# DLRM tower kernel: first hot table split into two halves, index load moved to the sync queue, and PSUM turn schedule rearranged across the tiles

A Trainium2 kernel in raw Bass, reviewed for correctness before it was run.

## The reference

~~~python
import numpy as np
import jax
import jax.numpy as jnp
def _softmax(x, axis=-1):
    return jax.nn.softmax(x, axis=axis)
def _gelu(x):
    return jax.nn.gelu(x, approximate=True)
def _silu(x):
    return jax.nn.silu(x)
def _sigmoid(x):
    return jax.nn.sigmoid(x)
def _layernorm(x, axis=-1, eps=1e-05):
    m = jnp.mean(x, axis=axis, keepdims=True)
    v = jnp.var(x, axis=axis, keepdims=True)
    return (x - m) / jnp.sqrt(v + eps)
def _scatter_add(tgt, idx, src, axis=0):
    return tgt.at[idx].add(src)
def _segment_sum(src, seg, n):
    return jax.ops.segment_sum(src, seg, n)
kernel_name = 'mk_dlrm_tower_d1_rec_r8_4ba464'
def setup_inputs(seed: int=0):
    np.random.seed(seed)
    _w = jnp.asarray
    def _rec_inputs():
        import jax
        import jax.numpy as jnp
        _tk = jax.random.key(seed)
        ids = jnp.stack([jax.random.randint(jax.random.fold_in(_tk, 200 + f), (512,), 0, v, jnp.int32) for f, v in enumerate([125000, 1000, 1250, 1250, 1250, 1000, 1250, 1000, 1250, 1000, 12500, 12500, 1000, 12500, 1250, 1250, 12500, 12500, 1000, 1250, 12500, 1250, 12500, 12500, 1000, 1000])], axis=1)
        tbl_0 = 0.05 * jax.random.normal(jax.random.fold_in(_tk, 500 + 0), (125000, 128), jnp.float32)
        tbl_1 = 0.05 * jax.random.normal(jax.random.fold_in(_tk, 500 + 1), (1000, 128), jnp.float32)
        tbl_2 = 0.05 * jax.random.normal(jax.random.fold_in(_tk, 500 + 2), (1250, 128), jnp.float32)
        tbl_3 = 0.05 * jax.random.normal(jax.random.fold_in(_tk, 500 + 3), (1250, 128), jnp.float32)
        tbl_4 = 0.05 * jax.random.normal(jax.random.fold_in(_tk, 500 + 4), (1250, 128), jnp.float32)
        tbl_5 = 0.05 * jax.random.normal(jax.random.fold_in(_tk, 500 + 5), (1000, 128), jnp.float32)
        tbl_6 = 0.05 * jax.random.normal(jax.random.fold_in(_tk, 500 + 6), (1250, 128), jnp.float32)
        tbl_7 = 0.05 * jax.random.normal(jax.random.fold_in(_tk, 500 + 7), (1000, 128), jnp.float32)
        tbl_8 = 0.05 * jax.random.normal(jax.random.fold_in(_tk, 500 + 8), (1250, 128), jnp.float32)
        tbl_9 = 0.05 * jax.random.normal(jax.random.fold_in(_tk, 500 + 9), (1000, 128), jnp.float32)
        tbl_10 = 0.05 * jax.random.normal(jax.random.fold_in(_tk, 500 + 10), (12500, 128), jnp.float32)
        tbl_11 = 0.05 * jax.random.normal(jax.random.fold_in(_tk, 500 + 11), (12500, 128), jnp.float32)
        tbl_12 = 0.05 * jax.random.normal(jax.random.fold_in(_tk, 500 + 12), (1000, 128), jnp.float32)
        tbl_13 = 0.05 * jax.random.normal(jax.random.fold_in(_tk, 500 + 13), (12500, 128), jnp.float32)
        tbl_14 = 0.05 * jax.random.normal(jax.random.fold_in(_tk, 500 + 14), (1250, 128), jnp.float32)
        tbl_15 = 0.05 * jax.random.normal(jax.random.fold_in(_tk, 500 + 15), (1250, 128), jnp.float32)
        tbl_16 = 0.05 * jax.random.normal(jax.random.fold_in(_tk, 500 + 16), (12500, 128), jnp.float32)
        tbl_17 = 0.05 * jax.random.normal(jax.random.fold_in(_tk, 500 + 17), (12500, 128), jnp.float32)
        tbl_18 = 0.05 * jax.random.normal(jax.random.fold_in(_tk, 500 + 18), (1000, 128), jnp.float32)
        tbl_19 = 0.05 * jax.random.normal(jax.random.fold_in(_tk, 500 + 19), (1250, 128), jnp.float32)
        tbl_20 = 0.05 * jax.random.normal(jax.random.fold_in(_tk, 500 + 20), (12500, 128), jnp.float32)
        tbl_21 = 0.05 * jax.random.normal(jax.random.fold_in(_tk, 500 + 21), (1250, 128), jnp.float32)
        tbl_22 = 0.05 * jax.random.normal(jax.random.fold_in(_tk, 500 + 22), (12500, 128), jnp.float32)
        tbl_23 = 0.05 * jax.random.normal(jax.random.fold_in(_tk, 500 + 23), (12500, 128), jnp.float32)
        tbl_24 = 0.05 * jax.random.normal(jax.random.fold_in(_tk, 500 + 24), (1000, 128), jnp.float32)
        tbl_25 = 0.05 * jax.random.normal(jax.random.fold_in(_tk, 500 + 25), (1000, 128), jnp.float32)
        _rk = jax.random.fold_in(_tk, 7)
        r_dense_x = -0.000514642 + 1.00011 * jax.random.normal(jax.random.fold_in(_rk, 101), (512, 128), jnp.float32)
        W_top1 = 0.0456912 * jax.random.normal(jax.random.fold_in(_tk, 801), (479, 512), jnp.float32)
        W_top2 = 0.0441942 * jax.random.normal(jax.random.fold_in(_tk, 802), (512, 256), jnp.float32)
        W_top3 = 0.0625 * jax.random.normal(jax.random.fold_in(_tk, 803), (256, 1), jnp.float32)
        b_top1 = jnp.zeros((512,), jnp.float32)
        b_top2 = jnp.zeros((256,), jnp.float32)
        return (r_dense_x, ids, tbl_0, tbl_1, tbl_2, tbl_3, tbl_4, tbl_5, tbl_6, tbl_7, tbl_8, tbl_9, tbl_10, tbl_11, tbl_12, tbl_13, tbl_14, tbl_15, tbl_16, tbl_17, tbl_18, tbl_19, tbl_20, tbl_21, tbl_22, tbl_23, tbl_24, tbl_25, W_top1, b_top1, W_top2, b_top2, W_top3)
    r_dense_x, ids, tbl_0, tbl_1, tbl_2, tbl_3, tbl_4, tbl_5, tbl_6, tbl_7, tbl_8, tbl_9, tbl_10, tbl_11, tbl_12, tbl_13, tbl_14, tbl_15, tbl_16, tbl_17, tbl_18, tbl_19, tbl_20, tbl_21, tbl_22, tbl_23, tbl_24, tbl_25, W_top1, b_top1, W_top2, b_top2, W_top3 = _rec_inputs()
    def _L0_rec_setup():
        import jax, jax.numpy as jnp
        import numpy as np
        F = 26
        D = 128
        B = 2048
        _TRIU_I, _TRIU_J = np.triu_indices(F + 1, k=1)
        _TRIU_I = jnp.asarray(_TRIU_I)
        _TRIU_J = jnp.asarray(_TRIU_J)
        key = jax.random.key(seed)
        k1, k2 = jax.random.split(key)
        sparse_x = jax.random.normal(k1, (B, F, D), dtype=jnp.float32)
        dense_x = jax.random.normal(k2, (B, D), dtype=jnp.float32)
        return {'sparse_x': sparse_x, 'dense_x': dense_x}
    _L0_rec_all = _L0_rec_setup()
    _L0_rec_in = {k: v for k, v in _L0_rec_all.items() if k in ()}
    del _L0_rec_all
    return {'r_dense_x': r_dense_x, 'ids': ids, 'tbl_0': tbl_0, 'tbl_1': tbl_1, 'tbl_2': tbl_2, 'tbl_3': tbl_3, 'tbl_4': tbl_4, 'tbl_5': tbl_5, 'tbl_6': tbl_6, 'tbl_7': tbl_7, 'tbl_8': tbl_8, 'tbl_9': tbl_9, 'tbl_10': tbl_10, 'tbl_11': tbl_11, 'tbl_12': tbl_12, 'tbl_13': tbl_13, 'tbl_14': tbl_14, 'tbl_15': tbl_15, 'tbl_16': tbl_16, 'tbl_17': tbl_17, 'tbl_18': tbl_18, 'tbl_19': tbl_19, 'tbl_20': tbl_20, 'tbl_21': tbl_21, 'tbl_22': tbl_22, 'tbl_23': tbl_23, 'tbl_24': tbl_24, 'tbl_25': tbl_25, 'W_top1': W_top1, 'b_top1': b_top1, 'W_top2': W_top2, 'b_top2': b_top2, 'W_top3': W_top3}
def reference(r_dense_x, ids, tbl_0, tbl_1, tbl_2, tbl_3, tbl_4, tbl_5, tbl_6, tbl_7, tbl_8, tbl_9, tbl_10, tbl_11, tbl_12, tbl_13, tbl_14, tbl_15, tbl_16, tbl_17, tbl_18, tbl_19, tbl_20, tbl_21, tbl_22, tbl_23, tbl_24, tbl_25, W_top1, b_top1, W_top2, b_top2, W_top3):
    import jax
    import jax.numpy as jnp
    def _L0_rec_ref(sparse_x, dense_x):
        import jax, jax.numpy as jnp
        import numpy as np
        F = 26
        D = 128
        B = 2048
        _TRIU_I, _TRIU_J = np.triu_indices(F + 1, k=1)
        _TRIU_I = jnp.asarray(_TRIU_I)
        _TRIU_J = jnp.asarray(_TRIU_J)
        combined = jnp.concatenate([sparse_x, dense_x[:, None, :]], axis=1)
        interact = jnp.einsum('bfd,bgd->bfg', combined, combined)
        return interact[:, _TRIU_I, _TRIU_J]
    e = jnp.stack([tbl_0[ids[:, 0]], tbl_1[ids[:, 1]], tbl_2[ids[:, 2]], tbl_3[ids[:, 3]], tbl_4[ids[:, 4]], tbl_5[ids[:, 5]], tbl_6[ids[:, 6]], tbl_7[ids[:, 7]], tbl_8[ids[:, 8]], tbl_9[ids[:, 9]], tbl_10[ids[:, 10]], tbl_11[ids[:, 11]], tbl_12[ids[:, 12]], tbl_13[ids[:, 13]], tbl_14[ids[:, 14]], tbl_15[ids[:, 15]], tbl_16[ids[:, 16]], tbl_17[ids[:, 17]], tbl_18[ids[:, 18]], tbl_19[ids[:, 19]], tbl_20[ids[:, 20]], tbl_21[ids[:, 21]], tbl_22[ids[:, 22]], tbl_23[ids[:, 23]], tbl_24[ids[:, 24]], tbl_25[ids[:, 25]]], axis=1)
    z = _L0_rec_ref(e, r_dense_x)
    z = z.reshape(z.shape[0], -1)
    h = jnp.concatenate([z, r_dense_x], axis=1)
    h = jnp.maximum(h @ W_top1 + b_top1, 0.0)
    h = jnp.maximum(h @ W_top2 + b_top2, 0.0)
    y = h @ W_top3
    return y
_drawn_inputs = setup_inputs
def setup_inputs(seed=0):
    import zlib
    import numpy as np
    out = dict(_drawn_inputs(seed))
    spreads = {'b_top1': (0.0, 0.1), 'b_top2': (0.0, 0.1)}
    factors = {}
    for name, (base, spread) in spreads.items():
        noise = np.random.default_rng([zlib.crc32(name.encode()), seed]).standard_normal(out[name].shape)
        drawn = base * np.exp(spread * noise) if base else spread * noise
        out[name] = jnp.asarray(drawn.astype(out[name].dtype))
    for name, factor in factors.items():
        out[name] = (out[name] * factor).astype(out[name].dtype)
    return out
~~~

## The kernel before

This version passed the check below.

~~~python
from contextlib import ExitStack
import concourse.bass as bass
from concourse import mybir
F32 = mybir.dt.float32
F16 = mybir.dt.float16
BF16 = mybir.dt.bfloat16
U32 = mybir.dt.uint32
I32 = mybir.dt.int32
I16 = mybir.dt.int16
ALU = mybir.AluOpType
ACT = mybir.ActivationFunctionType
P = 128
BATCH = 512
D = 128
TILES = BATCH // P
NTAB = 26
NVEC = NTAB + 1
SLOTS = 32
FIRST = 7
FEW = [(a, g) for g in range(FIRST) for a in range(g)]
QUAD = 4
NCOL = NVEC - FIRST
PART_COLS = NCOL // 4
BATCH_AT = [0, 48, 96, P]
BATCHES = len(BATCH_AT) - 1
SPARE = SLOTS - NVEC
FEW_PER_CHUNK = 4 * SPARE
FEW_CHUNKS = -(-len(FEW) // FEW_PER_CHUNK)
FEW_COLS = (FEW_CHUNKS - 1) * P + SLOTS
FEW_PARTS = 3
FEW_GO = len(FEW) // FEW_PARTS
ALONE = 3
assert len(FEW) == FEW_PARTS * FEW_GO and FEW_CHUNKS == 2 and len(FEW) - FEW_PER_CHUNK <= SPARE
GRAM_ROWS = SLOTS * (QUAD - 1) + NVEC
H1, H2 = 512, 256
HC1 = H1 // P
BANK = 512
WARM_UP = 8
RING = 3
HOT = [1, 5, 7, 9, 12, 18, 24]
HOT_ROWS = 1000
HOT_PARTS = 125
CHUNKS = HOT_ROWS // HOT_PARTS
PADDED_ROWS = P * CHUNKS
COLD = [f for f in range(NTAB) if f not in HOT]
GROUP_SIZES = [3, 4, 4, 4, 2, 1, 1]
LATE_HOT = 25
ROW_GROUP = 5
IDS_A_LOAD = 32
ROWS_FIRST = 64
LATE_TILE = 2
SLOT_FIELD = [NTAB] + COLD + HOT
LOOKUPS = HOT + [LATE_HOT]
assert COLD[-1] == LATE_HOT
TURNED = 1 + len(COLD)
GROUPS = [list(range(1 + sum(GROUP_SIZES[:g]), 1 + sum(GROUP_SIZES[:g + 1]))) for g in range(len(GROUP_SIZES))]
assert GROUPS[-1] == [TURNED - 1] and GROUPS[ROW_GROUP] == [TURNED - 2]
NG = len(GROUPS)
def groups_of(t):
    return NG if t < LATE_TILE else NG - 1
FEW_AFTER = 2
TURNS_AFTER = [[[1], [2, 3], [4, 5], [6]], [[1, 2], [3, 4], [5], []], [[1, 2], [3], [5], [4]]]
ORDER = [None, range(NG), range(NG - 1), [0] + [g for after in TURNS_AFTER[2] for g in after]]
EARLY_TURNS = [[], [0], [1], [2, 3], [4, 5, 6], []]
def build(nc, x, x_t, ids, row_ids, hot_ids_in, hot_tables, tables, w1_pairs, w1_dense, b1, w2, b2, w3, out):
    n_hot = len(HOT)
    n_look = len(LOOKUPS)
    assert all(t.shape[0] == PADDED_ROWS for t in hot_tables)
    with ExitStack() as ctx:
        def sb(name, shape, dt):
            return ctx.enter_context(nc.sbuf_tensor(name, shape, dt))
        def psum(name, shape, dt=F32):
            return ctx.enter_context(nc.psum_tensor(name, shape, dt))
        def sem(name):
            return ctx.enter_context(nc.semaphore(name))
        idx = sb("idx", [P, TILES, NTAB], U32)
        rows = sb("rows", [P, TILES, TURNED, D], F32)
        ident = sb("ident", [P, P], F32)
        XT = sb("XT", [P, BATCH, SLOTS], F32)
        denseT = sb("denseT", [P, BATCH], F32)
        few = sb("few", [P, TILES, FEW_COLS], F32)
        few_prod = sb("few_prod", [P, 2, D], F32)
        PAIRS = sb("PAIRS", [P, PART_COLS, BATCH], F32)
        W1P = sb("W1P", [P, PART_COLS, H1], F32)
        W1D = sb("W1D", [P, H1], F32)
        W2 = sb("W2", [P, HC1, H2], F32)
        W3 = sb("W3", [P, H2], F32)
        B1 = sb("B1", [P, HC1], F32)
        B2 = sb("B2", [P, H2], F32)
        h1 = sb("h1", [P, HC1, P], F32)
        h2 = sb("h2", [P, H2], F32)
        h2_prod = sb("h2_prod", [P, H2], F32)
        y = sb("y", [P, TILES], F32)
        hot_tab = [sb(f"hot_tab{i}", [P, CHUNKS * D], F32) for i in range(RING)]
        hot_rest = [sb(f"hot_rest{i}", [P, CHUNKS * D], F32) for i in range(2)]
        hot_low = [sb(f"hot_low{i}", [P, CHUNKS * D], BF16) for i in range(2)]
        hot_ids = sb("hot_ids", [P, n_look, BATCH], I16)
        onehot = [sb(f"onehot{i}", [P, CHUNKS, BATCH], BF16) for i in range(2)]
        first_row_i = sb("first_row_i", [P, 1], I32)
        first_row = sb("first_row", [P, 1], F32)
        turn_ps = [psum(f"turn_ps{i}", [P, BANK]) for i in range(2)]
        gram_ps = psum("gram_ps", [P, 4, BANK])
        h1_ps = psum("h1_ps", [P, HC1, P])
        h2_ps = psum("h2_ps", [P, BANK])
        idx_in = sem("idx_in")
        dense_in = sem("dense_in")
        dense_t_in = sem("dense_t_in")
        dense_placed = sem("dense_placed")
        w1_in = sem("w1_in")
        w2_in = sem("w2_in")
        bias_in = sem("bias_in")
        w3_in = sem("w3_in")
        hot_in = [sem(f"hot_in{i}") for i in range(RING)]
        ids_first_in = sem("ids_first_in")
        ids_next_in = sem("ids_next_in")
        ids_rest_in = sem("ids_rest_in")
        rows_fetched = sem("rows_fetched")
        gathered = [sem(f"gathered{g}") for g in range(NG)]
        ident_zero = sem("ident_zero")
        ident_ready = sem("ident_ready")
        iota_ready = sem("iota_ready")
        first_row_ready = sem("first_row_ready")
        padding_clear = sem("padding_clear")
        few_cleared = sem("few_cleared")
        rest_ready = sem("rest_ready")
        low_ready = sem("low_ready")
        onehot_ready = sem("onehot_ready")
        turned = sem("turned")
        turn_read = {"act": sem("turn_read_act"), "dve": sem("turn_read_dve")}
        gram_ready = sem("gram_ready")
        few_step = sem("few_step")
        pairs_zero = sem("pairs_zero")
        pairs_act = sem("pairs_act")
        pairs_dve = sem("pairs_dve")
        h1_sum = sem("h1_sum")
        h1_ready = sem("h1_ready")
        h2_sum = sem("h2_sum")
        h2_biased = sem("h2_biased")
        h1_ready_dve = sem("h1_ready_dve")
        y_ready = sem("y_ready")
        stored = sem("stored")
        block = ctx.enter_context(nc.Block())
        last_hot = ("hot", n_hot - 1, 1, TILES)
        late_hot = ("hot", n_hot, LATE_TILE, TILES)
        fills = []
        for n in range(n_hot - 1):
            fills += [("hot", n, 0, TILES)] + [("turn", 0, g) for g in EARLY_TURNS[n]]
        fills.append(("hot", n_hot - 1, 0, 1))
        n_first = len(fills)
        fills.append(("turn", 1, 0))
        for t in range(TILES):
            fills.append(("few", t))
            if t == 0:
                fills.append(last_hot)
            if t < TILES - 1:
                fills += [("turn", t + 1, g) for g in ORDER[t + 1] if t or g]
            if t == LATE_TILE - 1:
                fills.append(late_hot)
        fill_no = {item: i for i, item in enumerate(fills)}
        reader = ["act" if i < n_first or item in (last_hot, late_hot) or (item[0] == "turn" and item[2] % 2 == 0) else "dve"
                  for i, item in enumerate(fills)]
        few_bank = {t: turn_ps[fill_no[("few", t)] % 2] for t in range(TILES)}
        other_bank = turn_ps[1 - fill_no[("few", TILES - 1)] % 2]
        def fill_bank(i):
            early = [turn_ps[0][:], turn_ps[1][:], gram_ps[:, 0, :], gram_ps[:, 1, :]]
            return early[i % 4] if i < n_first else turn_ps[i % 2][:]
        def bank_before(i):
            if i < n_first:
                return i - 4
            return max([j for j in range(n_first) if j % 4 == i % 2], default=-1) if i - 2 < n_first else i - 2
        def wait_emptied(eng, upto):
            for who in ("act", "dve"):
                count = reader[:upto + 1].count(who)
                if count:
                    eng.wait_ge(turn_read[who], count)
        def fills_for_tile(t):
            return max(i for i, item in enumerate(fills)
                       if (item[2] <= t < item[3] if item[0] == "hot" else item[0] == "turn" and item[1] == t))
        def hot_done(n):
            return max(i for i, item in enumerate(fills) if item[:2] == ("hot", n)) + 1
        def gather_count(g):
            return len(GROUPS[g])
        def load_hot(eng, n):
            if n >= RING:
                eng.wait_ge(turned, hot_done(n - RING))
            eng.dma_start(hot_tab[n % RING][:], hot_tables[n].rearrange("(p c) d -> p (c d)", c=CHUNKS)) \
                .then_inc(hot_in[n % RING], 16)
        @block.sync
        def _(sp):
            def fetch_rows(lo, hi):
                s = GROUPS[ROW_GROUP][0]
                table = tables[SLOT_FIELD[s]]
                for a in range(lo, hi, IDS_A_LOAD):
                    _, picked = nc.values_load_multi_w_load_instructions(
                        row_ids[0:1, a:a + IDS_A_LOAD], engines=[mybir.EngineType.SP], min_val=0,
                        max_val=table.shape[0] - 1,
                        skip_runtime_bounds_check_because="the lookup's ids are rows of their table by definition")
                    for k, row in enumerate(picked):
                        sp.dma_start(rows[a + k:a + k + 1, TILES - 1, s, :], table[bass.ds(row, 1), :]) \
                            .then_inc(rows_fetched, 16)
            load_hot(sp, 0)
            sp.dma_start(hot_ids[:, 1:3, :], hot_ids_in[:, 1:3, :]).then_inc(ids_next_in, 16)
            load_hot(sp, 1)
            sp.dma_start(rows[:, :, 0, :], x.rearrange("(p t) d -> p t d", t=TILES)).then_inc(dense_in, 16)
            sp.dma_start(hot_ids[:, 3:n_look, :], hot_ids_in[:, 3:n_look, :]).then_inc(ids_rest_in, 16)
            sp.dma_start(denseT[:], x_t).then_inc(dense_t_in, 16)
            load_hot(sp, 2)
            fetch_rows(0, ROWS_FIRST)
            sp.dma_start(W1P[:], w1_pairs).then_inc(w1_in, 16)
            sp.dma_start(W1D[:], w1_dense).then_inc(w1_in, 16)
            sp.dma_start(B1[:], b1).then_inc(bias_in, 16)
            sp.dma_start(B2[:], b2).then_inc(w3_in, 16)
            sp.dma_start(W2[:], w2.rearrange("(c p) n -> p c n", p=P)).then_inc(w2_in, 16)
            sp.dma_start(W3[:], w3).then_inc(w3_in, 16)
            fetch_rows(ROWS_FIRST, P)
            sp.wait_ge(y_ready, TILES)
            sp.dma_start(out.rearrange("(p t) o -> p (t o)", t=TILES), y[:]).then_inc(stored, 16)
            sp.wait_ge(stored, 16)
        @block.gpsimd
        def _(pool):
            pool.wait_ge(ident_zero, 1)
            pool.affine_select(out=ident[:], in_=ident[:], compare_op=ALU.not_equal, fill=1.0, base=0,
                               pattern=[[-1, P]], channel_multiplier=1).then_inc(ident_ready, 1)
            pool.iota(first_row_i[:], pattern=[[1, 1]], base=0, channel_multiplier=-CHUNKS).then_inc(iota_ready, 1)
            nc.gpsimd.memset(few[:], 0.0).then_inc(few_cleared, 1)
            pool.wait_ge(idx_in, 16)
            for t in range(TILES):
                for g in range(groups_of(t)):
                    if t == TILES - 1 and g == ROW_GROUP:
                        continue
                    if t:
                        pool.wait_ge(gathered[g], 16 * gather_count(g) * t)
                    for s in GROUPS[g]:
                        f = SLOT_FIELD[s]
                        pool.indirect_dma_start(
                            rows[:, t, s, :], None, tables[f],
                            bass.IndirectOffsetOnAxis(ap=idx[:, t, f:f + 1], axis=0)) \
                            .then_inc(gathered[g], 16)
        def empty_bank(eng, copy, i):
            eng.wait_ge(turned, i + 1)
            ps = fill_bank(i)
            item = fills[i]
            if item[0] == "hot":
                _, n, a, b = item
                slot = TURNED + n if n < n_hot else TURNED - 1
                copy(XT[:, a * P:b * P, slot], ps[:, 0:(b - a) * P]).then_inc(turn_read[reader[i]], 1)
                return
            _, t, g = item
            s0, n = GROUPS[g][0], len(GROUPS[g])
            here = slice(t * P, (t + 1) * P)
            copy(XT[:, here, s0:s0 + n],
                 ps[:, 0:n * P].rearrange("d (f s) -> d s f", f=n)).then_inc(turn_read[reader[i]], 1)
        def h1_out(t, n):
            if t == TILES - 1:
                return [h1_ps[:, 0, :], gram_ps[:, 2, 0:P], other_bank[:, 0:P], few_bank[t][:, 0:P]][n]
            return h1_ps[:, n, :]
        def move_pairs(eng, copy, t, i, quads, done):
            eng.wait_ge(gram_ready, BATCHES * t + i + 1)
            fours = (BATCH_AT[i + 1] - BATCH_AT[i]) // (2 * QUAD)
            banks = gram_ps[:, 2 * (i % 2):2 * (i % 2) + 2, 0:fours * QUAD * NCOL]
            b0, b1 = t * P + BATCH_AT[i], t * P + BATCH_AT[i + 1]
            for j in quads:
                for s in range(4):
                    cols = slice(j * NCOL + s * PART_COLS, j * NCOL + (s + 1) * PART_COLS)
                    src = banks[32 * j:32 * j + NVEC].rearrange("a k (q n) -> a k q n", q=fours)[:, :, :, cols]
                    dst = PAIRS[32 * s:32 * s + NVEC, :, b0:b1] \
                        .rearrange("a n (k q j) -> a k q j n", q=fours, j=QUAD)[:, :, :, j, :]
                    last = copy(dst, src)
            last.then_inc(done, 1)
        @block.scalar
        def _(act):
            def copy(dst, src):
                return nc.scalar.copy(dst, src)
            def relu1(t, n):
                nc.scalar.activation(h1[:, n, :], h1_out(t, n), ACT.Relu,
                                     bias=B1[:, n:n + 1]).then_inc(h1_ready, 1)
            def zero_pairs(a, b):
                zeros = few[:, 0:1, 0:P].broadcast_to([P, b - a, P])
                for c in range(TILES):
                    cols = slice(c * P, (c + 1) * P)
                    last = nc.scalar.activation(PAIRS[:, a:b, cols], zeros, ACT.Identity)
                last.then_inc(pairs_zero, 1)
            act.dma_start(idx[:], ids).then_inc(idx_in, 16)
            act.dma_start(hot_ids[:, 0, :], hot_ids_in[:, 0, :]).then_inc(ids_first_in, 16)
            act.wait_ge(few_cleared, 1)
            zero_pairs(0, PART_COLS // 2)
            zero_pairs(PART_COLS // 2, PART_COLS)
            nc.scalar.activation(XT[:, :, NVEC:SLOTS], few[:, 0:1, 0:SPARE].broadcast_to([P, BATCH, SPARE]),
                                 ACT.Identity).then_inc(padding_clear, 1)
            act.wait_ge(dense_t_in, 16)
            copy(XT[:, :, 0], denseT[:]).then_inc(dense_placed, 1)
            for i in range(n_first):
                empty_bank(act, copy, i)
                if fills[i][0] == "hot" and RING <= fills[i][1] + RING < n_look:
                    load_hot(act, fills[i][1] + RING)
            def first_layer(t):
                if t == 0:
                    act.wait_ge(bias_in, 16)
                act.wait_ge(h1_sum, t + 1)
                for n in range(HC1):
                    relu1(t, n)
            empty_bank(act, copy, fill_no[("turn", 1, 0)])
            for t in range(TILES):
                for i in range(BATCHES):
                    move_pairs(act, copy, t, i, (0, 1), pairs_act)
                if t == 0:
                    empty_bank(act, copy, fill_no[last_hot])
                if t == TILES - 1:
                    break
                for g in range(0 if t else 2, groups_of(t + 1), 2):
                    empty_bank(act, copy, fill_no[("turn", t + 1, g)])
                if t == LATE_TILE - 1:
                    empty_bank(act, copy, fill_no[late_hot])
                first_layer(t)
            for n in (0, 2):
                act.wait_ge(h1_sum, t + n + 1)
                relu1(t, n)
        @block.vector
        def _(dve):
            def copy(dst, src):
                return nc.vector.tensor_copy(dst, src)
            def few_pairs(t, part):
                if part == 0:
                    dve.wait_ge(few_cleared, 1)
                    if t == 0:
                        dve.wait_ge(pairs_zero, 2)
                    dve.wait_ge(dense_in, 16)
                for g in range(NG):
                    if GROUPS[g][0] < FIRST:
                        dve.wait_ge(gathered[g], 16 * gather_count(g) * (t + 1))
                for i in range(part * FEW_GO, (part + 1) * FEW_GO):
                    a, g = FEW[i]
                    step = len(FEW) * t + i
                    if step and step % ALONE == 0:
                        dve.wait_ge(few_step, step)
                    elif step >= 2:
                        dve.wait_ge(few_step, step - 1)
                    col = few_place(i)[1] * P + few_place(i)[0]
                    nc.vector.tensor_tensor_reduce(
                        out=few_prod[:, step % 2, :], in0=rows[:, t, a, :], in1=rows[:, t, g, :], scale=1.0,
                        scalar=0.0, op0=ALU.mult, op1=ALU.add,
                        accum_out=few[:, t, col:col + 1]).then_inc(few_step, 1)
            def add_few(t):
                here = slice(t * P, (t + 1) * P)
                dve.wait_ge(pairs_act, BATCHES * (t + 1))
                dve.wait_ge(pairs_dve, BATCHES * (t + 1))
                dve.wait_ge(turned, fill_no[("few", t)] + 1)
                nc.vector.tensor_tensor(PAIRS[:, 0, here], PAIRS[:, 0, here], few_bank[t][:, 0:P], ALU.add)
                nc.vector.tensor_tensor(PAIRS[0:SLOTS, 1, here], PAIRS[0:SLOTS, 1, here],
                                        few_bank[t][0:SLOTS, P:2 * P], ALU.add).then_inc(turn_read["dve"], 1)
            def relu_dve(t, n):
                dve.wait_ge(h1_sum, t + n + 1)
                nc.vector.tensor_scalar(h1[:, n, :], h1_out(t, n), B1[:, n:n + 1], 0.0,
                                        ALU.add, ALU.max).then_inc(h1_ready_dve, 1)
            def finish(t):
                dve.wait_ge(h2_sum, t + 1)
                if t:
                    dve.wait_ge(y_ready, t)
                else:
                    dve.wait_ge(w3_in, 32)
                nc.vector.tensor_tensor(h2[:], h2_ps[:, 0:H2], B2[:], ALU.add).then_inc(h2_biased, 1)
                dve.wait_ge(h2_biased, t + 1)
                nc.vector.scalar_tensor_tensor(h2_prod[:], h2[:], 0.0, W3[:], ALU.max, ALU.mult,
                                               accum_out=y[:, t:t + 1]).then_inc(y_ready, 1)
            nc.vector.memset(ident[:], 0.0).then_inc(ident_zero, 1)
            dve.wait_ge(iota_ready, 1)
            copy(first_row[:], first_row_i[:]).then_inc(first_row_ready, 1)
            def prepare_table(n, samples):
                b = n % 2
                part = slice(0, HOT_PARTS)
                tab = hot_tab[n % RING][part, :]
                if n >= 2:
                    dve.wait_ge(turned, hot_done(n - 2))
                dve.wait_ge([ids_first_in, ids_next_in, ids_next_in, ids_rest_in][min(n, 3)], 16)
                for k in range(CHUNKS):
                    nc.vector.tensor_scalar(onehot[b][part, k, samples], hot_ids[part, n, samples],
                                            first_row[part, 0:1], float(k),
                                            ALU.add, ALU.is_equal).then_inc(onehot_ready, 1)
                dve.wait_ge(hot_in[n % RING], 16 * (n // RING + 1))
                high = tab.bitcast(BF16)[:, 1::2]
                nc.vector.tensor_tensor(hot_rest[b][part, :], tab, high, ALU.subtract).then_inc(rest_ready, 1)
                dve.wait_ge(rest_ready, n + 1)
                mid = hot_rest[b][part, :].bitcast(BF16)[:, 1::2]
                nc.vector.tensor_tensor(hot_low[b][part, :], hot_rest[b][part, :], mid,
                                        ALU.subtract).then_inc(low_ready, 1)
            dve.wait_ge(first_row_ready, 1)
            for n in range(n_hot):
                prepare_table(n, slice(0, BATCH))
            for part in range(FEW_PARTS):
                few_pairs(0, part)
            for t in range(TILES):
                for i in range(BATCHES):
                    move_pairs(dve, copy, t, i, (2, 3), pairs_dve)
                add_few(t)
                if t:
                    finish(t - 1)
                if t == TILES - 1:
                    break
                for part in range(FEW_PARTS):
                    few_pairs(t + 1, part)
                    empty_bank(dve, copy, fill_no[("turn", t + 1, 2 * part + 1)])
                if t == LATE_TILE - 2:
                    prepare_table(n_hot, slice(LATE_TILE * P, BATCH))
            dve.wait_ge(bias_in, 16)
            relu_dve(t, 1)
            relu_dve(t, 3)
            finish(t)
        @block.tensor
        def _(pe):
            pe.wait_ge(ident_ready, 1)
            for _ in range(WARM_UP):
                nc.tensor.matmul(h2_ps[:, 0:P], ident[:], ident[:], start=True, stop=True)
            def bank_free(i):
                if bank_before(i) >= 0:
                    wait_emptied(pe, bank_before(i))
            def fill(item):
                i = fill_no[item]
                ps = fill_bank(i)
                bank_free(i)
                if item[0] == "hot":
                    _, n, lo, hi = item
                    b = n % 2
                    ps = ps[:, 0:(hi - lo) * P]
                    part = slice(0, HOT_PARTS)
                    words = [hot_tab[n % RING][part, :].bitcast(BF16), hot_rest[b][part, :].bitcast(BF16)]
                    pe.wait_ge(hot_in[n % RING], 16 * (n // RING + 1))
                    for which in range(3):
                        if which == 1:
                            pe.wait_ge(rest_ready, n + 1)
                        if which == 2:
                            pe.wait_ge(low_ready, n + 1)
                        for k in range(CHUNKS):
                            if which == 0:
                                pe.wait_ge(onehot_ready, CHUNKS * n + k + 1)
                            if which < 2:
                                w = words[which][:, 2 * k * D + 1:2 * (k + 1) * D:2]
                            else:
                                w = hot_low[b][part, k * D:(k + 1) * D]
                            last = nc.tensor.matmul(ps, w, onehot[b][part, k, lo * P:hi * P],
                                                    start=(which == 0 and k == 0), stop=(which == 2 and k == CHUNKS - 1))
                    last.then_inc(turned, 1)
                    return
                _, t, g = item
                if t == TILES - 1 and g == ROW_GROUP:
                    pe.wait_ge(rows_fetched, 16 * P)
                else:
                    pe.wait_ge(gathered[g], 16 * gather_count(g) * (t + 1))
                for k, s in enumerate(GROUPS[g]):
                    last = nc.tensor.transpose(ps[:, k * P:(k + 1) * P], rows[:, t, s, :], ident[:])
                last.then_inc(turned, 1)
            def turn_few(t):
                i = fill_no[("few", t)]
                bank_free(i)
                pe.wait_ge(few_step, len(FEW) * (t + 1))
                nc.tensor.transpose(few_bank[t][:, 0:P], few[:, t, 0:P], ident[:])
                nc.tensor.transpose(few_bank[t][0:SLOTS, P:2 * P], few[:, t, P:FEW_COLS], ident[:]).then_inc(turned, 1)
            def gram(t, i):
                if i == 0:
                    wait_emptied(pe, max(n_first - 1, fills_for_tile(t)))
                b = BATCHES * t + i
                if b >= 2:
                    pe.wait_ge(pairs_act, b - 1)
                    pe.wait_ge(pairs_dve, b - 1)
                fours = (BATCH_AT[i + 1] - BATCH_AT[i]) // (2 * QUAD)
                for q in range(2 * fours):
                    s0 = t * P + BATCH_AT[i] + q * QUAD
                    four = XT[:, s0:s0 + QUAD, :]
                    o = (q % fours) * QUAD * NCOL
                    last = nc.tensor.matmul(gram_ps[0:GRAM_ROWS, 2 * (i % 2) + q // fours, o:o + QUAD * NCOL],
                                            four.rearrange("d s f -> d (s f)")[:, 0:GRAM_ROWS], four[:, :, FIRST:NVEC],
                                            start=True, stop=True)
                last.then_inc(gram_ready, 1)
            def layer1_dense(t, n):
                nc.tensor.matmul(h1_out(t, n), W1D[:, n * P:(n + 1) * P], denseT[:, t * P:(t + 1) * P],
                                 start=True, stop=False)
            def layer1_pairs(t, n):
                order = list(range(FEW_CHUNKS, PART_COLS)) + list(range(FEW_CHUNKS))
                for k in order:
                    if n == 0 and k == order[0]:
                        pe.wait_ge(pairs_act, BATCHES * (t + 1))
                        pe.wait_ge(pairs_dve, BATCHES * (t + 1))
                    if n == 0 and k == 0:
                        wait_emptied(pe, fill_no[("few", t)])
                    last = nc.tensor.matmul(h1_out(t, n), W1P[:, k, n * P:(n + 1) * P], PAIRS[:, k, t * P:(t + 1) * P],
                                            start=False, stop=(k == order[-1]))
                if t == TILES - 1 or n == HC1 - 1:
                    last.then_inc(h1_sum, 1)
            def layer2(t):
                if t:
                    pe.wait_ge(y_ready, t)
                for k in range(HC1):
                    if t == TILES - 1 and k % 2:
                        pe.wait_ge(h1_ready_dve, k // 2 + 1)
                    else:
                        pe.wait_ge(h1_ready, HC1 * t + (k // 2 if t == TILES - 1 else k) + 1)
                    last = nc.tensor.matmul(h2_ps[:, 0:H2], h1[:, k, :], W2[:, k, :], start=(k == 0), stop=(k == HC1 - 1))
                last.then_inc(h2_sum, 1)
            for item in fills[:n_first]:
                fill(item)
            fill(("turn", 1, 0))
            pe.wait_ge(padding_clear, 1)
            pe.wait_ge(dense_placed, 1)
            for t in range(TILES):
                if t:
                    turn_few(t)
                for i in range(BATCHES):
                    gram(t, i)
                    if t == 0 and i == FEW_AFTER:
                        turn_few(t)
                if t == 0:
                    fill(last_hot)
                    pe.wait_ge(w1_in, 32)
                else:
                    if t == 1:
                        pe.wait_ge(w2_in, 16)
                    layer2(t - 1)
                if t == TILES - 1:
                    break
                if t:
                    fill(("turn", t + 1, 0))
                    pe.wait_ge(h1_ready, HC1 * t)
                for n in range(HC1):
                    layer1_dense(t, n)
                    layer1_pairs(t, n)
                    for g in TURNS_AFTER[t][n]:
                        fill(("turn", t + 1, g))
                    if t == LATE_TILE - 1 and n == HC1 - 2:
                        fill(late_hot)
            pe.wait_ge(pairs_act, BATCHES * (t + 1) - 1)
            pe.wait_ge(pairs_dve, BATCHES * (t + 1) - 1)
            for n in range(HC1 - 1):
                layer1_dense(t, n)
            for n in range(HC1):
                if n == HC1 - 1:
                    layer1_dense(t, n)
                layer1_pairs(t, n)
            layer2(t)
def few_place(i):
    chunk, i = divmod(i, FEW_PER_CHUNK)
    quadrant, row = divmod(i, SPARE)
    return SLOTS * quadrant + NVEC + row, chunk
def pair_rows():
    rows = []
    slot = {f: s for s, f in enumerate(SLOT_FIELD)}
    n = 0
    for i in range(NVEC):
        for j in range(i + 1, NVEC):
            a, g = sorted((slot[i], slot[j]))
            if g < FIRST:
                rows.append((*few_place(FEW.index((a, g))), n))
            else:
                s, k = divmod(g - FIRST, PART_COLS)
                rows.append((32 * s + a, k, n))
            n += 1
    return rows, n
def kernel(**inputs):
    import numpy as _np
    import concourse.bacc as _bacc
    from concourse import mybir as _mybir
    from concourse.bass_utils import run_bass_kernel_spmd as _run
    nc = _bacc.Bacc("TRN2", target_bir_lowering=False, num_devices=1)
    arrays, args = {}, {}
    def give(name, a):
        a = _np.ascontiguousarray(a)
        arrays[f"in_{name}_dram"] = a
        args[name] = nc.dram_tensor(f"in_{name}_dram", a.shape, _mybir.dt.from_np(a.dtype), kind="ExternalInput").ap()
        return args[name]
    x = give("r_dense_x", inputs["r_dense_x"])
    x_t = give("x_t", _np.asarray(inputs["r_dense_x"]).reshape(P, TILES, D).transpose(2, 1, 0).reshape(D, BATCH))
    by_tile = _np.asarray(inputs["ids"]).reshape(P, TILES, NTAB)
    ids = give("ids", by_tile.view(_np.uint32))
    hot_ids = _np.ascontiguousarray(by_tile.transpose(2, 1, 0)[LOOKUPS]).view(_np.int16)[..., ::2].reshape(len(LOOKUPS), BATCH)
    row_ids = give("row_ids", by_tile[:, TILES - 1, SLOT_FIELD[GROUPS[ROW_GROUP][0]]].reshape(1, P))
    hot_ids = give("hot_ids", _np.broadcast_to(hot_ids, (P, *hot_ids.shape)))
    tables = [give(f"tbl_{f}", inputs[f"tbl_{f}"]) for f in range(NTAB)]
    fill_up = _np.zeros((PADDED_ROWS - HOT_ROWS, D), _np.float32)
    hot_tables = [give(f"hot_{f}", _np.concatenate([_np.asarray(inputs[f"tbl_{f}"]), fill_up])) for f in LOOKUPS]
    w1 = _np.asarray(inputs["W_top1"])
    where, n_pairs = pair_rows()
    p, k, r = (_np.array(c) for c in zip(*where))
    w1_pairs = _np.zeros((P, PART_COLS, H1), w1.dtype)
    w1_pairs[p, k] = w1[r]
    w1p = give("w1_pairs", w1_pairs)
    w1d = give("w1_dense", w1[n_pairs:])
    b1 = give("b_top1", _np.asarray(inputs["b_top1"]).reshape(HC1, P).T)
    w2 = give("W_top2", inputs["W_top2"])
    b2 = give("b_top2", _np.broadcast_to(_np.asarray(inputs["b_top2"]), (P, H2)))
    w3 = give("W_top3", _np.broadcast_to(_np.asarray(inputs["W_top3"]).reshape(H2), (P, H2)))
    out = nc.dram_tensor("out_0_dram", (BATCH, 1), _mybir.dt.float32, kind="ExternalOutput").ap()
    build(nc, x, x_t, ids, row_ids, hot_ids, hot_tables, tables, w1p, w1d, b1, w2, b2, w3, out)
    r = _run(nc, [arrays], core_ids=[0])
    return r.results[0]["out_0_dram"]
~~~

## The change

The change shortens the start of the kernel. The first one-hot lookup table arrives in two DMAs, so the vector and tensor engines can begin on its first four chunks while the rest is in flight, and the gather ids move to the front of the sync queue. The early transposes are spread more evenly over the hot lookups, and the order of the last tile's transposes is rearranged. The transpose of the few-pair products now follows the third Gram batch in every tile, so the Gram products start sooner.

~~~diff
--- before.py
+++ after.py
@@ -40,8 +40,9 @@
 HOT = [1, 5, 7, 9, 12, 18, 24]
 HOT_ROWS = 1000
 HOT_PARTS = 125
 CHUNKS = HOT_ROWS // HOT_PARTS
+HALF_COLS = CHUNKS * D // 2
 PADDED_ROWS = P * CHUNKS
 COLD = [f for f in range(NTAB) if f not in HOT]
 GROUP_SIZES = [3, 4, 4, 4, 2, 1, 1]
 LATE_HOT = 25
@@ -58,11 +59,11 @@
 NG = len(GROUPS)
 def groups_of(t):
     return NG if t < LATE_TILE else NG - 1
 FEW_AFTER = 2
-TURNS_AFTER = [[[1], [2, 3], [4, 5], [6]], [[1, 2], [3, 4], [5], []], [[1, 2], [3], [5], [4]]]
+TURNS_AFTER = [[[1], [2, 3], [4, 5], [6]], [[1, 2], [3, 4], [5], []], [[1, 2], [5], [3], [4]]]
 ORDER = [None, range(NG), range(NG - 1), [0] + [g for after in TURNS_AFTER[2] for g in after]]
-EARLY_TURNS = [[], [0], [1], [2, 3], [4, 5, 6], []]
+EARLY_TURNS = [[], [0], [1], [2, 3], [4, 5], [6]]
 def build(nc, x, x_t, ids, row_ids, hot_ids_in, hot_tables, tables, w1_pairs, w1_dense, b1, w2, b2, w3, out):
     n_hot = len(HOT)
     n_look = len(LOOKUPS)
     assert all(t.shape[0] == PADDED_ROWS for t in hot_tables)
@@ -109,8 +110,9 @@
         w1_in = sem("w1_in")
         w2_in = sem("w2_in")
         bias_in = sem("bias_in")
         w3_in = sem("w3_in")
+        hot_half_in = sem("hot_half_in")
         hot_in = [sem(f"hot_in{i}") for i in range(RING)]
         ids_first_in = sem("ids_first_in")
         ids_next_in = sem("ids_next_in")
         ids_rest_in = sem("ids_rest_in")
@@ -179,8 +181,19 @@
         def hot_done(n):
             return max(i for i, item in enumerate(fills) if item[:2] == ("hot", n)) + 1
         def gather_count(g):
             return len(GROUPS[g])
+        def half_of(half):
+            if half is None:
+                return range(CHUNKS), slice(0, 2 * HALF_COLS)
+            return range(half * CHUNKS // 2, (half + 1) * CHUNKS // 2), slice(half * HALF_COLS, (half + 1) * HALF_COLS)
+        def words_done(n, half):
+            return 1 if half == 0 else n + 2
+        def wait_table(eng, n, half):
+            if half == 0:
+                eng.wait_ge(hot_half_in, 16)
+            else:
+                eng.wait_ge(hot_in[n % RING], 16 * (n // RING + 1))
         def load_hot(eng, n):
             if n >= RING:
                 eng.wait_ge(turned, hot_done(n - RING))
             eng.dma_start(hot_tab[n % RING][:], hot_tables[n].rearrange("(p c) d -> p (c d)", c=CHUNKS)) \
@@ -197,9 +210,13 @@
                         skip_runtime_bounds_check_because="the lookup's ids are rows of their table by definition")
                     for k, row in enumerate(picked):
                         sp.dma_start(rows[a + k:a + k + 1, TILES - 1, s, :], table[bass.ds(row, 1), :]) \
                             .then_inc(rows_fetched, 16)
-            load_hot(sp, 0)
+            sp.dma_start(idx[:], ids).then_inc(idx_in, 16)
+            for half in range(2):
+                cols = slice(half * HALF_COLS, (half + 1) * HALF_COLS)
+                sp.dma_start(hot_tab[0][:, cols], hot_tables[0].rearrange("(p c) d -> p (c d)", c=CHUNKS)[:, cols]) \
+                    .then_inc(hot_half_in if half == 0 else hot_in[0], 16)
             sp.dma_start(hot_ids[:, 1:3, :], hot_ids_in[:, 1:3, :]).then_inc(ids_next_in, 16)
             load_hot(sp, 1)
             sp.dma_start(rows[:, :, 0, :], x.rearrange("(p t) d -> p t d", t=TILES)).then_inc(dense_in, 16)
             sp.dma_start(hot_ids[:, 3:n_look, :], hot_ids_in[:, 3:n_look, :]).then_inc(ids_rest_in, 16)
@@ -279,9 +296,8 @@
                 for c in range(TILES):
                     cols = slice(c * P, (c + 1) * P)
                     last = nc.scalar.activation(PAIRS[:, a:b, cols], zeros, ACT.Identity)
                 last.then_inc(pairs_zero, 1)
-            act.dma_start(idx[:], ids).then_inc(idx_in, 16)
             act.dma_start(hot_ids[:, 0, :], hot_ids_in[:, 0, :]).then_inc(ids_first_in, 16)
             act.wait_ge(few_cleared, 1)
             zero_pairs(0, PART_COLS // 2)
             zero_pairs(PART_COLS // 2, PART_COLS)
@@ -367,23 +383,28 @@
             copy(first_row[:], first_row_i[:]).then_inc(first_row_ready, 1)
             def prepare_table(n, samples):
                 b = n % 2
                 part = slice(0, HOT_PARTS)
-                tab = hot_tab[n % RING][part, :]
                 if n >= 2:
                     dve.wait_ge(turned, hot_done(n - 2))
                 dve.wait_ge([ids_first_in, ids_next_in, ids_next_in, ids_rest_in][min(n, 3)], 16)
-                for k in range(CHUNKS):
+                for half in ([0, 1] if n == 0 else [None]):
+                    prepare_part(n, samples, half)
+            def prepare_part(n, samples, half):
+                b = n % 2
+                part = slice(0, HOT_PARTS)
+                chunks, cols = half_of(half)
+                for k in chunks:
                     nc.vector.tensor_scalar(onehot[b][part, k, samples], hot_ids[part, n, samples],
                                             first_row[part, 0:1], float(k),
                                             ALU.add, ALU.is_equal).then_inc(onehot_ready, 1)
-                dve.wait_ge(hot_in[n % RING], 16 * (n // RING + 1))
+                wait_table(dve, n, half)
+                tab, rest = hot_tab[n % RING][part, cols], hot_rest[b][part, cols]
                 high = tab.bitcast(BF16)[:, 1::2]
-                nc.vector.tensor_tensor(hot_rest[b][part, :], tab, high, ALU.subtract).then_inc(rest_ready, 1)
-                dve.wait_ge(rest_ready, n + 1)
-                mid = hot_rest[b][part, :].bitcast(BF16)[:, 1::2]
-                nc.vector.tensor_tensor(hot_low[b][part, :], hot_rest[b][part, :], mid,
-                                        ALU.subtract).then_inc(low_ready, 1)
+                nc.vector.tensor_tensor(rest, tab, high, ALU.subtract).then_inc(rest_ready, 1)
+                dve.wait_ge(rest_ready, words_done(n, half))
+                mid = rest.bitcast(BF16)[:, 1::2]
+                nc.vector.tensor_tensor(hot_low[b][part, cols], rest, mid, ALU.subtract).then_inc(low_ready, 1)
             dve.wait_ge(first_row_ready, 1)
             for n in range(n_hot):
                 prepare_table(n, slice(0, BATCH))
             for part in range(FEW_PARTS):
@@ -422,15 +443,17 @@
                     b = n % 2
                     ps = ps[:, 0:(hi - lo) * P]
                     part = slice(0, HOT_PARTS)
                     words = [hot_tab[n % RING][part, :].bitcast(BF16), hot_rest[b][part, :].bitcast(BF16)]
-                    pe.wait_ge(hot_in[n % RING], 16 * (n // RING + 1))
-                    for which in range(3):
+                    passes = [(half, which) for half in ([0, 1] if n == 0 else [None]) for which in range(3)]
+                    for half, which in passes:
+                        if which == 0:
+                            wait_table(pe, n, half)
                         if which == 1:
-                            pe.wait_ge(rest_ready, n + 1)
+                            pe.wait_ge(rest_ready, words_done(n, half))
                         if which == 2:
-                            pe.wait_ge(low_ready, n + 1)
-                        for k in range(CHUNKS):
+                            pe.wait_ge(low_ready, words_done(n, half))
+                        for k in half_of(half)[0]:
                             if which == 0:
                                 pe.wait_ge(onehot_ready, CHUNKS * n + k + 1)
                             if which < 2:
                                 w = words[which][:, 2 * k * D + 1:2 * (k + 1) * D:2]
@@ -500,13 +523,11 @@
             fill(("turn", 1, 0))
             pe.wait_ge(padding_clear, 1)
             pe.wait_ge(dense_placed, 1)
             for t in range(TILES):
-                if t:
-                    turn_few(t)
                 for i in range(BATCHES):
                     gram(t, i)
-                    if t == 0 and i == FEW_AFTER:
+                    if i == FEW_AFTER:
                         turn_few(t)
                 if t == 0:
                     fill(last_hot)
                     pe.wait_ge(w1_in, 32)
~~~

## The check

The check is the build for the chip, then a run in the instruction-level simulator with its race detector on. The run must end, and the outputs must be finite and agree with the reference within bounds. The ways it can end:

A. it passes
B. a data race: two accesses to the same memory (SBUF, PSUM or DRAM) that nothing orders, a PSUM bank conflict among them
C. a semaphore race: a wait that different increments can meet, or an increment or clear that is not ordered with a wait and can change what the wait sees
D. deadlock or hang: instructions wait on each other for ever, whether the build finds the cycle, the simulator stops, or the run times out
E. NaN or inf turns up in an output or on the way
F. wrong values: finite, but they differ from the reference by more than the check allows
G. a read of memory that was never written or still holds another tile's data, or an access out of bounds
H. the build refuses the kernel: no space, an operand or instruction that the hardware rules do not allow, or a check of the builder such as low-precision accumulation
I. the chip stops the program with an error

## The review, before the run

**Half tables.** `hot_half_in` receives 16 from half 0. `hot_in[0]` receives 16 from half 1, then 32 and 48 from tables 3 and 6, which matches `16 * (n // RING + 1)`.

`rest_ready` and `low_ready` now gain two for table 0 and one for each later table. The cumulative count is therefore n + 2, as `words_done` returns, with 1 for half 0.

`onehot_ready` still rises in k order. `start` falls on half 0, pass 0, k=0, and `stop` on half 1, pass 2, k=7. Chunk 4 begins at float column 512, which equals `HALF_COLS`. Refilling `hot_tab[0]` with table 3 still waits for `turned >= hot_done(0)`, after both halves are consumed. Safe.

The bitcast now acts on a column slice with a nonzero offset. The last dimension stays contiguous, so only a small builder risk remains.

**Index load.** One DMA, one increment of 16, one wait on `idx_in`. Safe.

**EARLY_TURNS.** There are still 6 + 7 + 1 = 14 early fills. ACT empties them in list order, and `bank_before` is i − 4. Safe.

**turn_few after gram(t, 2).** The few fills are numbers 15, 23, 31 and 38. Each still comes in PE order at its place in `fills`, so the numbering of `turned` holds. DVE reaches `add_few(t)` only after its three `move_pairs`, and gram(t, 2) needs only counts up to 3t + 1. No cycle.

**TURNS_AFTER[2].** This place deserves the least trust. The row is now `[[1, 2], [5], [3], [4]]`, so tile 3's turns are filled in the order 0, 1, 2, 5, 3, 4:

- 32: g0, ACT, bank 0
- 33: g1, DVE, bank 1
- 34: g2, ACT, bank 0
- 35: g5, DVE, bank 1
- 36: g3, DVE, bank 0
- 37: g4, ACT, bank 1
- 38: few 3, DVE, bank 0

ACT empties g = 0, 2, 4, which is still in fill order. DVE empties with `empty_bank(dve, copy, fill_no[("turn", t + 1, 2 * part + 1)])`, so g = 1, 3, 5. That means fills 33, 36, 35, which is no longer fill order.

`wait_emptied` counts readers: `reader[:upto + 1].count(who)`. This is valid only if each engine empties its fills in fill order.

DVE's fills up to 35 are 15, 17, 19, 21, 23, 25, 27, 29, 31, 33 and 35, so the count is 11. Before fill 37, PE calls `wait_emptied(pe, 35)` and waits for `turn_read["dve"] >= 11`. DVE's eleventh increment now comes from emptying fill 36. Fill 35 gives only the twelfth.

So PE may transpose group 4 into `turn_ps[1][:, 0:256]` once DVE has copied fill 36. DVE must first run the seven reduces of `few_pairs(3, 2)`, and only then copies fill 35 from `turn_ps[1][:, 0:128]`.

PE's other wait there, on `gathered[4]`, does not cover that read. DVE's `turned >= 36` orders its read after fill 35 but not against fill 37. The write and the read of the same PSUM bank are unordered.

In practice PE very probably wins. Tile 3's slot for group 5 would then hold group 4's first vector, so the values would be wrong too. The race detector should report the access first.

**No deadlock here.** Fill 36 needs only the DVE count through 34, which is 10. `turned` reaches 37 and DVE continues. Fill 38 and gram(3, 0) wait for DVE count 12, which includes both copies.

**Semaphores.** `turn_read["dve"]` is raised only by DVE and `turned` only by PE, each in program order. No wait is ambiguous in the sense of C. The count simply stands for the wrong fill.

**Other tiles.** For tiles 1 and 2 the DVE order 1, 3, 5 matches the fill order. Numerics, shapes and uninitialised reads are otherwise unchanged.

Chances: A 4%, B 80%, C 2%, D 2%, E 1%, F 8%, G 1%, H 2%, I 0%.
Forecast: B

## The result

The version failed with a data race.

~~~text
PsumBankConflict: PSUM bank conflict (core 0): DVE READ(turn_ps1) and the earlier PE WRITE(turn_ps1) both use PSUM bank 1, partitions 0-31, and nothing orders them: the earlier instruction is PE instruction #480 and engine DVE is only synchronized with PE instructions through #472. Two engines may not access one 2048-byte PSUM bank within the same 32-partition quadrant at the same time, reads included and whether or not their bytes overlap (here partitions 0-127 on PE and 0-127 on DVE): the bank is one single-ported RAM per partition and the hardware does not arbitrate. On trn2 the NEFF runs to completion and NRT reports TRAINIUM_NC_ERROR_TYPE_PSUM_COLLISION (NRT_EXEC_COMPLETED_WITH_ERR, code 1004), a colliding read can return corrupted data and a colliding Activation or DVE write is mostly dropped; measured for every pairing of a PE write, an Activation read or write and a DVE read or write in one block, clean across quadrants and across banks. Order the two with a semaphore wait, or put them on different banks. (neuron-cc's scheduler fences such pairs, in a pass concourse does not run; Tile serializes the accesses to each PSUM bank.)
Prior Instruction I-2639 :  PE Matmult out=[dt.float32@turn_ps1_set+128:[[512, 128], [1, 128]]] in=[dt.float32@ident_set:[[128, 128], [1, 128]], dt.float32@rows_set+9856:[[10240, 128], [1, 128]]] start_tensor_calc=True stop_tensor_calc=True is_transpose=True tile_size=(128, 128) tile_position=(0, 0)  update:S[turned]++1
Current Instruction I-1877 : DVE TensorCopy wait:S[turned]>=36 out=[dt.float32@XT_set+12306:[[16384, 128], [32, 128]]] in=[dt.float32@turn_ps1_set:[[512, 128], [1, 128]]]  update:S[turn_read_dve]++1
~~~

## The repair

A later version passed the same check. Against the failing version:

~~~diff
--- before.py
+++ after.py
@@ -417,9 +417,9 @@
                     finish(t - 1)
                 if t == TILES - 1:
                     break
-                for part in range(FEW_PARTS):
+                for part, g in enumerate([g for g in ORDER[t + 1] if g % 2]):
                     few_pairs(t + 1, part)
-                    empty_bank(dve, copy, fill_no[("turn", t + 1, 2 * part + 1)])
+                    empty_bank(dve, copy, fill_no[("turn", t + 1, g)])
                 if t == LATE_TILE - 2:
                     prepare_table(n_hot, slice(LATE_TILE * P, BATCH))
             dve.wait_ge(bias_in, 16)
~~~

## Why

**The lines.** The fault comes from two lines that must agree on an order. The change turned the last row of `TURNS_AFTER` into `[[1, 2], [5], [3], [4]]`, so PE fills tile 3's turns in the order 0, 1, 2, 5, 3, 4. DVE still empties with `empty_bank(dve, copy, fill_no[("turn", t + 1, 2 * part + 1)])`, which is 1, 3, 5.

**The arithmetic.** The early part has 14 fills, numbers 0 to 13. Counting on through `fills`, tile 3's turns are 32 (g0), 33 (g1), 34 (g2), 35 (g5), 36 (g3) and 37 (g4). Banks alternate as `turn_ps[i % 2]`, so fills 35 and 37 share `turn_ps[1]`.

Before fill 37, PE waits through `count = reader[:upto + 1].count(who)` with `upto` 35. DVE's fills up to 35 are 15, 17, 19, 21, 23, 25, 27, 29, 31, 33 and 35, so PE waits for 11. That number covers fill 35 only if fill 35 is among the first eleven that DVE empties, as it is when DVE empties in fill order. DVE's eleventh increment in fact follows fill 36, and fill 35 is emptied twelfth. PE may therefore write fill 37 over fill 35 before DVE has read it.

**The message.** It names both parties.

- The DVE copy has `wait:S[turned]>=36`, which is `i + 1` for fill 35. It writes `XT_set+12306`, which is 3·128·32 + 18. That is tile 3, slot 18, the only slot of group 5.
- The PE transpose reads `rows_set+9856`. With 20·128 floats per tile, this is tile 3, slot 17, the second vector of group 4, and so fill 37.

The instruction numbers fit as well. DVE had already emptied fill 36, so it was synchronised with PE through that fill. After fill 36 come one `layer1_dense` matmul, five `layer1_pairs` matmuls and two transposes. That is eight instructions, the distance from #472 to #480.

The reported write covers columns 128 to 255, while the copy reads columns 0 to 127, so this pair is a bank conflict without common bytes. Group 4's first transpose precedes it on PE and writes exactly the columns the copy reads. By the order the message gives, the data of fill 35 was already gone.

**Before the change.** The order was 0, 1, 2, 3, 5, 4, whose odd groups are 1, 3, 5. Fill order and `2 * part + 1` agreed, and the count of 11 was correct.

**The repair.** `for part, g in enumerate([g for g in ORDER[t + 1] if g % 2]):` takes DVE's order from the list that numbers the fills, and `fill_no[("turn", t + 1, g)]` uses it. For tile 3 this gives 1, 5, 3, so the eleventh increment follows fill 35. PE's existing wait then really orders fill 37 after the read. For tiles 1 and 2 the list is still 1, 3, 5.

This is a cure: it restores the premise of the counting wait and hides nothing. ACT's loop over 0, 2, 4 still matches the fill order and needed no edit.

**Not involved.** The half-table loads, the moved index load, `EARLY_TURNS` and the later `turn_few` stay as they were in the repaired version, which passed. None of them changes the fill numbers in question.

**Not settled.** The run stopped at the conflict. Whether the outputs would have gone outside the bound is not shown.

## On a chip

Yes. By the code, nothing keeps PE from overwriting fill 35 before DVE copies it, and XT's slot 18 for tile 3 would then hold another vector with no error raised. If the two accesses met in time, the page "PSUM — Partial Sum Buffer" says that such a pair on one bank and quadrant raises a collision error and that the reader mostly gets wrong data; no run on a chip is shown.

## The review in hindsight

The forecast was right, and the deciding step was to number the fills and set the two orders side by side: "That means fills 33, 36, 35, which is no longer fill order." From there the review asked what the counting wait assumes, "This is valid only if each engine empties its fills in fill order", and worked it through to 11 against 12. The tool's operands confirm the bank, the fill being written and the slot being read.

One sentence of the review is true but does not give the strongest bound on what DVE knows of PE: it names `turned >= 36`. DVE has by then already emptied fill 36, whose wait is 37, and the tool's #472 reflects that stronger bound. It still falls short of fill 37, so the conclusion is unaffected.

The remark that PE very probably wins was a guess about timing, but the message agrees with it by calling the PE write the earlier one.

## What to carry to other kernels

A wait on a count of finished reads covers one particular read only if the reader finishes that read within that count. Where the count is taken from the writer's numbering, check that the reader's own order puts the same reads within it. When a change reorders a schedule table, find every loop that walks the same items by its own formula, and compare the two sequences for each engine and each trip. Take both orders from one list where possible, as the repair does. Two accesses to one PSUM bank and quadrant by different engines need ordering even where their columns differ.
